# A change to a kernel

A Trainium2 kernel in Tile for eight cores. Each change is traced through the code before it is run; then its result is given, and at the end why.

## The inputs

From the reference program:

~~~python
kernel_name = 'mk_adj_resnorm_d4_adj_r2_c8d3b8'
~~~

The reference program's inputs, by name, type and shape, before any split over the cores:

~~~text
x: bfloat16 [8192, 64]
adj: bfloat16 [8192, 8192]
L0_gnn_W: bfloat16 [64, 64]
L1_gnn_t: bfloat16 [1]
L2_gnn_W_weight: bfloat16 [64, 64]
L2_gnn_W_bias: bfloat16 [64]
L3_gnn_W_gat: bfloat16 [64, 64]
L3_gnn_a_gat: bfloat16 [128, 1]
L3_gnn_w_ih_e: bfloat16 [192, 128]
L3_gnn_w_hh_e: bfloat16 [192, 64]
L3_gnn_b_ih_e: bfloat16 [192]
L3_gnn_b_hh_e: bfloat16 [192]
L3_gnn_w_ih_n: bfloat16 [192, 64]
L3_gnn_w_hh_n: bfloat16 [192, 64]
L3_gnn_b_ih_n: bfloat16 [192]
L3_gnn_b_hh_n: bfloat16 [192]
~~~

## The kernel

This version passes the check below.

~~~python
from concourse import mybir
import concourse.bass as bass
from concourse.masks import make_identity
bf = mybir.dt.bfloat16
f32 = mybir.dt.float32
ALU = mybir.AluOpType
ACTF = mybir.ActivationFunctionType
AX = mybir.AxisListType.X
EPS = 1e-5
FLOOR = 2.0 ** -63
NEG = -9000000000000000.0
GROUPS = [list(range(8))]
def input_shard_spec():
    return {
        "adj": (("core_a", "core_b", "hbm"), None),
        "x": (("core_a", "core_b", "hbm"), None),
    }
def kernel(tc, ins, outs):
    nc = tc.nc
    adj, x, out = ins["adj"], ins["x"], outs[0]
    V, S, P, T = nc.vector, nc.scalar, nc.gpsimd, nc.tensor
    adj_v = adj[:, :].rearrange("(p b) j -> b p j", b=8)
    from contextlib import ExitStack
    with ExitStack() as es:
        sb = es.enter_context(tc.sbuf_pool(name="sb", bufs=1))
        natp = es.enter_context(tc.sbuf_pool(name="natp", bufs=5))
        ps = es.enter_context(tc.psum_pool(name="ps", bufs=1))
        def bank(k, shape, dt, nm):
            return ps.tile(shape, dt, name=nm, offset=2048 * k)
        ptn = [0]
        def pt_tile(shape, dt, nm):
            ptn[0] += 1
            return bank(1 + ptn[0] % 5, shape, dt, nm)
        YG = [(b, b + 1) for b in range(8)]
        YS = [sb.tile([128, 8, 4, 64], bf, name=f"ys{h}", tag=f"e{h}") for h in range(2)]
        X2 = [sb.tile([128, 8, 4, 64], bf, name=f"x2a{h}", tag=f"x2a{h}") for h in range(2)]
        ccm = (tc.collective(
            replica_groups=GROUPS,
            shared_outs=[t[:] for t in YS + X2],
            sems=len(YG) + 3))
        cc = ccm.__enter__()
        sems = list(cc.sems)
        def bcast(dst, src, pat="R p b f -> S p R b f"):
            s = sems.pop(0)
            inc = cc.remote_dma_broadcast_einops(dst, src, remote_sem=s, repeat=pat)
            cc.wait_inc(s, inc, acquire=[dst])
        S.preload_act_table_set("natural_log_exp_and_others")
        ET = mybir.EngineType
        ms = tc.manual_schedule(engines={ET.PE, ET.DVE, ET.Activation, ET.SP, ET.Pool})
        ms.__enter__()
        xs = sb.tile([128, 8, 64], bf, name="xs", tag="xs")
        S.dma_start(out=xs[:], in_=x[:, :].rearrange("(p b) d -> p b d", b=8))
        w0 = sb.tile([64, 64], bf, name="w0")
        S.dma_start(out=w0[:], in_=ins["L0_gnn_W"][:, :])
        w2 = sb.tile([64, 64], bf, name="w2")
        w2a = sb.tile([65, 64], bf, name="w2a")
        wg = sb.tile([64, 64], bf, name="wg")
        av = sb.tile([64, 2], bf, name="av")
        wie = sb.tile([96, 2, 128], bf, name="wie")
        whh = sb.tile([96, 3, 2, 64], bf, name="whh")
        bb = sb.tile([1, 4, 192], bf, name="bb")
        dgb = sb.tile([128, 8], bf, name="dgb")
        pid = nc.sync.partition_id()
        dv = adj[:, bass.ds(pid * 1024, 1024)]
        dv = bass.AP(tensor=dv.tensor, offset=dv.offset, ap=[[8 * 8193, 128], [8193, 8]], runtime_checks=dv.runtime_checks)
        small = [(wie[:], ins["L3_gnn_w_ih_e"][:, :].rearrange("(s p) k -> p s k", p=96))]
        for k, nm in enumerate(["L3_gnn_w_hh_e", "L3_gnn_w_hh_n", "L3_gnn_w_ih_n"]):
            small.append((whh[:, k, :, :], ins[nm][:, :].rearrange("(s p) k -> p s k", p=96)))
        small += [(wg[:], ins["L3_gnn_W_gat"][:, :]),
                  (w2[:], ins["L2_gnn_W_weight"][:, :]),
                  (w2a[64:65, :], ins["L2_gnn_W_bias"][:].rearrange("(o n) -> o n", o=1)),
                  (av[:], ins["L3_gnn_a_gat"][:, 0].rearrange("(s d) -> d s", d=64))]
        for k, nm in enumerate(["L3_gnn_b_ih_e", "L3_gnn_b_hh_e", "L3_gnn_b_ih_n", "L3_gnn_b_hh_n"]):
            small.append((bb[:, k, :], ins[nm][:].rearrange("(o n) -> o n", o=1)))
        small.append((dgb[:], dv))
        nat = []
        for n in range(32):
            b, q = n // 4, n % 4
            t = natp.tile([128, 2048], bf, name="nat", tag="nat")
            nat.append(t)
            if n == 31:
                nc.sync.dma_start(out=t[:, 0:1024], in_=adj_v[b][:, 6144:7168])
                nc.sync.dma_start(out=t[:, 1024:2048], in_=adj_v[b][:, 7168:8192])
            else:
                nc.sync.dma_start(out=t[:], in_=adj_v[b][:, q * 2048:(q + 1) * 2048])
            if 3 <= n < 3 + len(small):
                nc.sync.dma_start(out=small[n - 3][0], in_=small[n - 3][1])
        ident = sb.tile([128, 128], bf, name="ident")
        make_identity(nc, ident[:])
        zero = sb.tile([128, 512], bf, name="zero", tag="zero")
        V.memset(zero[:], 0.0)
        cst = sb.tile([128, 4], f32, name="cst")
        V.memset(cst[:, 0:1], EPS * EPS / 0.81)
        V.memset(cst[:, 1:2], EPS)
        wsum = sb.tile([64, 2], f32, name="wsum")
        w0c = sb.tile([64, 64], bf, name="w0c")
        xm = sb.tile([128, 8], f32, name="xm")
        xc = sb.tile([128, 8, 64], f32, name="xc", tag="xc")
        xT = sb.tile([66, 1024], bf, name="xT", tag="xT")
        y = sb.tile([128, 8, 64], f32, name="y", tag="y")
        w2s = sb.tile([128, 64], bf, name="w2s")
        GB = [(0, 2), (2, 4), (4, 8)]
        Zg = [bank([0, 6, 7][g], [128, b1 - b0, 64], f32, f"Z{g}") for g, (b0, b1) in enumerate(GB)]
        Z = [Zg[g][:, b - b0, :] for g, (b0, b1) in enumerate(GB) for b in range(b0, b1)]
        def prep_x():
            ptx = pt_tile([64, 1024], bf, "ptx")
            for b in range(8):
                T.transpose(ptx[:, b * 128:(b + 1) * 128], xs[:, b, :], ident[:])
            V.reduce_sum(wsum[:, 0:1], w0[:], axis=AX)
            V.tensor_scalar(wsum[:, 1:2], wsum[:, 0:1], -1.0 / 64, None, ALU.mult)
            V.tensor_scalar(w0c[:], w0[:], wsum[:, 1:2], None, ALU.add)
            S.copy(xT[0:64, :], ptx[:])
        def prep_y():
            pty = pt_tile([128, 8, 64], f32, "pty")
            for b in range(8):
                T.matmul(pty[:, b, :], xT[0:64, b * 128:(b + 1) * 128], w0c[:], start=True, stop=True)
            S.copy(y[:], pty[:])
        def prep_xc():
            V.reduce_sum(xm[:], xs[:], axis=AX)
            V.tensor_scalar(xm[:], xm[:], -1.0 / 64, None, ALU.mult)
            V.tensor_tensor(xc[:], xs[:], xm[:].unsqueeze(2).to_broadcast([128, 8, 64]), ALU.add)
        def prep_z():
            for g, (b0, b1) in enumerate(GB):
                T.matmul(Zg[g][:].rearrange("p b d -> p (b d)"), ident[:], zero[:, 0:64 * (b1 - b0)], start=True,
                         stop=False, skip_group_check=True)
        def prep_w2():
            ptw = pt_tile([128, 64], bf, "ptw")
            T.transpose(ptw[0:64, :], w2[:], ident[0:64, 0:64])
            T.transpose(ptw[64:128, :], w2[:], ident[0:64, 0:64])
            S.copy(w2s[:], ptw[:])
            S.copy(w2a[0:64, :], ptw[0:64, :])
        NA, NB = 256, 194
        wp = sb.tile([96, 2, 64], bf, name="wp")
        wl = sb.tile([96, 2], f32, name="wl")
        wA = sb.tile([128, NA], bf, name="wA")
        wB = sb.tile([128, NB], bf, name="wB")
        wAn = sb.tile([128, NA], bf, name="wAn")
        wBn = sb.tile([128, NB], bf, name="wBn")
        hA = sb.tile([65, NA], bf, name="hA")
        hB = sb.tile([65, 256], bf, name="hB")
        wgT = sb.tile([64, 64], bf, name="wgT")
        whT = sb.tile([64, 3, 192], bf, name="whT")
        ga = sb.tile([1, 66], f32, name="ga")
        gb = sb.tile([1, 64], bf, name="gb")
        br = sb.tile([1, 2, 256], bf, name="br")
        bs = sb.tile([1, 2, 64], f32, name="bs")
        dia = sb.tile([128, 8], f32, name="dia")
        dpos = sb.tile([128, 8], f32, name="dpos")
        dplus = sb.tile([128, 8], f32, name="dplus")
        hd = sb.tile([128, 8], f32, name="hd")
        d1 = sb.tile([128, 8], f32, name="d1")
        mhalf = sb.tile([128, 8], f32, name="mhalf")
        def w_a():
            for t in (wp, wA, wB, hA, hB, ga, gb):
                P.memset(t[:], 0.0)
            P.memset(mhalf[:], -0.5)
        def w_a2():
            P.tensor_scalar(wl[:], wie[:, :, 63], -1.0, None, ALU.mult)
            for s in range(2):
                P.tensor_scalar(wp[:, s, 1:64], wie[:, s, 0:63], wl[:, s:s + 1], None, ALU.add)
        def w_b():
            ptp = pt_tile([64, 192], bf, "ptp")
            for s in range(2):
                T.transpose(ptp[:, s * 96:(s + 1) * 96], wp[:, s, :], ident[0:96, 0:96])
            S.copy(wA[0:64, 0:192], ptp[:])
        def w_c():
            ptg = pt_tile([64, 64], bf, "ptg")
            T.transpose(ptg[:], wg[:], ident[0:64, 0:64])
            S.copy(wgT[:], ptg[:])
        def w_d():
            pth = pt_tile([64, 3, 192], bf, "pth")
            for k in range(3):
                for s in range(2):
                    T.transpose(pth[:, k, s * 96:(s + 1) * 96], whh[:, k, s, :], ident[0:96, 0:96])
            S.copy(whT[:], pth[:])
        def w_e():
            ptA = pt_tile([64, 192], f32, "ptA")
            T.matmul(ptA[:], wgT[:], whT[:, 2, :], start=True, stop=True)
            S.copy(wB[64:128, 0:192], ptA[:])
        def w_f():
            ptB = pt_tile([1, 64], f32, "ptB")
            T.matmul(ptB[:], av[:, 0:1], wgT[:], start=True, stop=True)
            S.copy(ga[:, 1:65], ptB[:])
            P.tensor_scalar(ga[:, 65:66], ga[:, 64:65], -1.0, None, ALU.mult)
            P.tensor_scalar(gb[:, 1:64], ga[:, 1:64], ga[:, 65:66], None, ALU.add)
        def w_g():
            ptC = pt_tile([64, 2], f32, "ptC")
            T.matmul(ptC[:, 0:1], gb[:], ident[0:1, 0:1], start=True, stop=True)
            S.copy(wB[0:64, 192:193], ptC[:, 0:1])
            P.memset(wB[0:1, 193:194], 1.0)
        def w_h():
            P.tensor_scalar(wAn[:], wA[:], -1.0, None, ALU.mult)
            P.tensor_scalar(wBn[:], wB[:], -1.0, None, ALU.mult)
        def w_i(k):
            t = (hA, hB)[k]
            P.tensor_copy(t[0:64, 0:128], whT[:, k, 0:128])
            P.tensor_scalar(t[0:64, 128:192], whT[:, k, 128:192], 0.5, None, ALU.mult)
            P.tensor_copy(t[0:64, 192:256], t[0:64, 128:192])
        def w_j(k):
            P.tensor_tensor(br[:, k, 0:128], bb[:, 2 * k, 0:128], bb[:, 2 * k + 1, 0:128], ALU.add)
            P.tensor_scalar(bs[:, k, :], bb[:, 2 * k + 1, 128:192], 0.5, None, ALU.mult)
            P.tensor_copy(br[:, k, 192:256], bs[:, k, :])
            P.tensor_tensor(br[:, k, 128:192], bs[:, k, :], bb[:, 2 * k, 128:192], ALU.add)
        def w_k():
            P.tensor_copy(dia[:], dgb[:])
            P.tensor_scalar(dpos[:], dia[:], 0.0, None, ALU.is_gt)
            P.tensor_scalar(dplus[:], dia[:], 0.0, None, ALU.max)
            P.tensor_scalar(hd[:], dia[:], 0.5, None, ALU.mult)
            P.tensor_scalar(d1[:], dia[:], 1.0, None, ALU.add)
        def w_x():
            P.memset(xT[64:65, :], 1.0)
        prep = {27: w_x, 0: w_a, 7: w_a2, 9: w_b, 10: prep_w2, 11: w_c, 12: w_d, 13: w_e, 14: w_f, 15: lambda: w_i(0),
                16: w_g, 17: lambda: w_i(1), 19: lambda: w_j(0), 21: lambda: w_j(1), 23: w_h, 25: w_k}
        AT = [sb.tile([128, 8, 8, 128], bf, name=f"at{R}") for R in range(8)]
        mins = sb.tile([128, 64], f32, name="mins")
        dacc = sb.tile([128, 8, 8], f32, name="dacc")
        V.memset(dacc[:], 0.0)
        deg = sb.tile([128, 8], f32, name="deg")
        dinv = sb.tile([128, 8], f32, name="dinv")
        lnd = sb.tile([128, 8], f32, name="lnd")
        yso = sb.tile([128, 8, 64], bf, name="yso", tag="yso")
        def l0_unit(ib, jb):
            for R in range(8):
                T.matmul(Z[ib], AT[R][:, ib, jb, :], YS[jb // 4][:, R, jb % 4, :],
                         start=False, stop=False, skip_group_check=True)
        units = {}
        for ib in range(8):
            for jb in range(8):
                units[ib, jb] = max(4 * ib + 4, 4 * jb + 10)
        def emit_units(n, k, test=lambda ib, jb: True):
            av_ = sorted((ib // 2 if ib < 4 else 2, units[ib, jb], ib, jb) for ib, jb in units if units[ib, jb] <= n and test(ib, jb))
            for _, _, ib, jb in av_[:k]:
                l0_unit(ib, jb)
                del units[ib, jb]
        def deg_a(b):
            V.reduce_sum(deg[:, b:b + 1], dacc[:, b, :], axis=AX)
            V.tensor_scalar(lnd[:, b:b + 1], deg[:, b:b + 1], 1.0, FLOOR, ALU.add, ALU.max)
            S.activation(lnd[:, b:b + 1], lnd[:, b:b + 1], ACTF.Ln)
            S.activation(dinv[:, b:b + 1], lnd[:, b:b + 1], ACTF.Exp, scale=-0.5)
        def deg_b(b):
            V.scalar_tensor_tensor(dinv[:, b:b + 1], deg[:, b:b + 1], -1.0, dinv[:, b:b + 1], ALU.is_gt, ALU.mult)
            V.tensor_scalar(yso[:, b, :], y[:, b, :], dinv[:, b:b + 1], None, ALU.mult)
            bcast(YS[b // 4][:, :, b % 4:b % 4 + 1, :], yso[:, b:b + 1, :])
        dve_sum = {1, 9, 17, 25}
        pool_sum = {2, 4, 6, 8, 10, 12, 14, 16, 18, 20, 22, 24, 26, 29}
        def trans(n, r2):
            b, q = n // 4, n % 4
            t, R = nat[n], q * 2 + r2
            pt = pt_tile([128, 1024], bf, "pt")
            for k in range(8):
                T.transpose(pt[:, k * 128:(k + 1) * 128], t[:, r2 * 1024 + k:(r2 + 1) * 1024:8], ident[:])
            def evac():
                V.tensor_scalar(AT[R][:, b, :, :].rearrange("p k i -> p (k i)"), pt[:], 0.0, None,
                                ALU.add, ALU.min, accum_out=mins[:, b * 8 + R:b * 8 + R + 1])
            return evac
        def dsum(eng, n, lo, hi, slot):
            b, q = n // 4, n % 4
            o = dacc[:, b, slot:slot + 1]
            if eng is S:
                jk = sb.tile([128, 2048], bf, name="jka", tag="G1a", bufs=1)
                S.activation(jk[:, lo:hi], nat[n][:, lo:hi], ACTF.Copy, accum_out=o)
            else:
                jk = sb.tile([128, hi - lo if eng is P else 2048], bf, name="jkv", tag="jkv" if eng is V else "HTs", bufs=1)
                eng.tensor_scalar(jk[:, 0:hi - lo], nat[n][:, lo:hi], 1.0, None, ALU.mult, ALU.add, accum_out=o)
        def psum_(n):
            b, q = n // 4, n % 4
            pa = sb.tile([128, 1024], f32, name="padd", tag="usq", bufs=1)
            P.tensor_tensor(pa[:], nat[n][:, 0:1024], nat[n][:, 1024:2048], ALU.add)
            def fin():
                jk = sb.tile([128, 2048], bf, name="jka", tag="G1a", bufs=1)
                S.activation(jk[:, 0:1024], pa[:], ACTF.Copy, accum_out=dacc[:, b, q:q + 1])
            return fin
        for n in range(31):
            b, q = n // 4, n % 4
            if n == 0:
                prep_x()
            if n in prep:
                prep[n]()
            fin = psum_(n) if n in pool_sum else None
            ev = [trans(n, 0), trans(n, 1)]
            if n == 0:
                prep_z()
            if n == 1:
                prep_y()
            ev[0]()
            if q == 0 and b:
                deg_a(b - 1)
            if n == 30:
                dsum(S, n, 0, 1024, 3)
            elif fin:
                fin()
            elif n not in dve_sum:
                dsum(S, n, 0, 2048, q)
            if n == 30:
                dsum(V, n, 1024, 2048, 2)
            ev[1]()
            if q == 0 and b:
                deg_b(b - 1)
            if n in dve_sum:
                dsum(V, n, 0, 2048, q)
            if n == 2:
                prep_xc()
            emit_units(n, 2 if n < 20 else 3)
        dsum(V, 31, 0, 1024, 4)
        ev = [trans(31, 0), trans(31, 1)]
        dsum(S, 31, 1024, 1536, 5)
        dsum(V, 31, 1536, 2048, 6)
        deg_a(7)
        ev[0]()
        deg_b(7)
        ev[1]()
        for k in range(2):
            nc.sync.dma_start(out=(hA, hB)[k][64:65, :], in_=br[:, k, :])
        emit_units(99, 99, lambda ib, jb: ib < 4 and jb < 7)
        emit_units(99, 8, lambda ib, jb: jb < 7)
        x2f = sb.tile([128, 8, 64], f32, name="x2f", tag="x2f")
        x2b = sb.tile([128, 8, 64], bf, name="x2b", tag="xs")
        usq = sb.tile([128, 16, 64], f32, name="usq", tag="usq")
        u, sq = usq[:, 0:8, :], usq[:, 8:16, :]
        st = sb.tile([128, 16, 8], f32, name="st")
        def bg(ap, b0, b1):
            return ap[:, b0:b1].unsqueeze(2).to_broadcast([128, b1 - b0, 64])
        def bc(ap, h):
            return bg(ap, 4 * h, 4 * h + 4)
        for g, (b0, b1) in enumerate(GB):
            emit_units(99, 99, lambda ib, jb: b0 <= ib < b1)
            bl, gs = range(b0, b1), slice(b0, b1)
            for b in bl:
                T.matmul(Z[b], ident[:], yso[:, b, :], start=False, stop=(b == b1 - 1), skip_group_check=True)
            for b in bl:
                V.scalar_tensor_tensor(u[:, b, :], Z[b], dinv[:, b:b + 1], xc[:, b, :], ALU.mult, ALU.add)
            for b in bl:
                V.scalar_tensor_tensor(sq[:, b, :], u[:, b, :], 1.0, u[:, b, :], ALU.mult, ALU.mult,
                                       accum_out=st[:, 0, b:b + 1])
            S.activation(st[:, 1, gs], st[:, 0, gs], ACTF.Ln, scale=(0.81 + EPS) / (64 * 0.81), bias=cst[:, 0:1])
            S.activation(st[:, 2, gs], st[:, 1, gs], ACTF.Exp, scale=-0.5)
            V.tensor_tensor(x2b[:, gs, :], u[:, gs, :], bg(st[:, 2, :], b0, b1), ALU.mult)
            bcast(X2[b0 // 4][:, :, b0 % 4:b0 % 4 + b1 - b0, :], x2b[:, gs, :])
            P.tensor_tensor(x2f[:, gs, :], u[:, gs, :], bg(st[:, 2, :], b0, b1), ALU.mult)
        def new_exchange(outs_, n):
            nonlocal ccm, cc
            ccm.__exit__(None, None, None)
            ccm = tc.collective(replica_groups=GROUPS, shared_outs=[t[:] for t in outs_], sems=n)
            cc = ccm.__enter__()
            sems.extend(cc.sems)
        X3 = [sb.tile([128, 8, 4, 66], bf, name=f"x3a{h}", tag=f"e{h}") for h in range(2)]
        new_exchange(X3, 3)
        HT = [bank(2 + h, [128, 512], f32, f"HT{h}") for h in range(2)]
        HTs = sb.tile([128, 1024], bf, name="HTs", tag="HTs")
        H = [bank([1, 4][h], [128, 4, 64], f32, f"H{h}") for h in range(2)]
        x3b = sb.tile([128, 8, 66], bf, name="x3b")
        x3f = sb.tile([128, 8, 64], f32, name="x3f", tag="xc")
        P.memset(x3b[:, :, 0:1], 1.0)
        P.memset(x3b[:, :, 65:66], 0.0)
        r = sb.tile([128, 8, 64], f32, name="r", tag="y")
        bst = sb.tile([128, 8, 6], f32, name="bst")
        bmv = sb.tile([128, 8, 2], f32, name="bmv")
        def own_T(src, b0, b1, bk):
            pt = bank(bk, [64, 128 * (b1 - b0)], bf, "pto")
            for b in range(b0, b1):
                T.transpose(pt[:, (b - b0) * 128:(b - b0 + 1) * 128], src(b), ident[:])
            S.copy(xT[0:64, b0 * 128:b1 * 128], pt[:])
        order = [(R, jb) for b0, b1 in GB for R in range(8) for jb in range(b0, b1)]
        def l2_tiles(h, lo, hi):
            for n in range(lo, hi):
                R, jb = order[n]
                par = (jb % 2) * 64
                T.matmul(HT[h][par:par + 64, :], X2[jb // 4][:, R, jb % 4, :], AT[R][:, 4 * h:4 * h + 4, jb, :],
                         start=(n < 2), stop=(n >= 62))
        def l2_evac(b0, b1):
            S.copy(HTs[:, b0 * 128:b1 * 128], HT[b0 // 4][:, (b0 % 4) * 128:(b0 % 4 + b1 - b0) * 128])
        def l2_out(b0, b1):
            for b in range(b0, b1):
                o = H[b // 4][:, b % 4, :]
                T.matmul(o, xT[0:65, b * 128:(b + 1) * 128], w2a[:], start=True, stop=False)
                T.matmul(o, HTs[:, b * 128:(b + 1) * 128], w2s[:], start=False, stop=True)
        def l2_epi(b0, b1):
            hs, bl = slice(b0, b1), range(b0, b1)
            S.activation(r[:, hs, :], H[b0 // 4][:, b0 % 4:b0 % 4 + b1 - b0, :], ACTF.Relu)
            for b in bl:
                V.scalar_tensor_tensor(sq[:, b, :], r[:, b, :], 1.0, r[:, b, :], ALU.mult, ALU.mult,
                                       accum_out=st[:, 3, b:b + 1])
            V.tensor_scalar(st[:, 3, hs], st[:, 3, hs], FLOOR, None, ALU.max)
            S.activation(st[:, 4, hs], st[:, 3, hs], ACTF.Ln)
            S.activation(st[:, 5, hs], st[:, 4, hs], ACTF.Exp, scale=0.5)
            yield
            V.tensor_scalar(st[:, 5, hs], st[:, 5, hs], 1e-7, None, ALU.add)
            V.reciprocal(st[:, 6, hs], st[:, 5, hs])
            for b in bl:
                V.scalar_tensor_tensor(u[:, b, :], r[:, b, :], st[:, 6, b:b + 1], x2f[:, b, :], ALU.mult, ALU.add)
            for b in bl:
                V.bn_stats(bst[:, b, :], u[:, b, :])
            for b in bl:
                V.bn_aggr(bmv[:, b, :], bst[:, b, :])
            S.activation(st[:, 9, hs], bmv[:, hs, 1], ACTF.Ln, bias=cst[:, 1:2])
            S.activation(st[:, 10, hs], st[:, 9, hs], ACTF.Exp, scale=-0.5)
            yield
            for b in bl:
                V.tensor_scalar(x3b[:, b, 1:65], u[:, b, :], bmv[:, b, 0:1], st[:, 10, b:b + 1], ALU.subtract, ALU.mult)
            bcast(X3[b0 // 4][:, :, b0 % 4:b0 % 4 + b1 - b0, :], x3b[:, hs, :])
            P.tensor_tensor(x3d[:, hs, 0:64], x3b[:, hs, 0:64], bg(dpos, b0, b1), ALU.mult)
            P.tensor_tensor(x3d[:, hs, 64:128], x3b[:, hs, 1:65], bg(dplus, b0, b1), ALU.mult)
            P.tensor_tensor(u[:, hs, :], u[:, hs, :], bg(bmv[:, :, 0], b0, b1), ALU.subtract)
            P.tensor_tensor(x3f[:, hs, :], u[:, hs, :], bg(st[:, 10, :], b0, b1), ALU.mult)
            yield
        chunks = [(0, 4, 4, 0, 2, 4), (4, 3, 4, 1, 2, 4), (7, 1, 8, 0, 1, 7)]
        SA = [bank(c[3], [128, c[1], 128], f32, f"SA{k}") for k, c in enumerate(chunks)]
        tiles = []
        for ci, (b0, nb, nj, _, _, _) in enumerate(chunks):
            for jb in range(0, 8, nj):
                for R in range(8):
                    tiles.append((ci, R, jb, R == 0 and jb == 0, R == 7 and jb + nj == 8))
        NT = len(tiles)
        masks = {}
        def mk(i):
            if i >= NT:
                return
            ci, R, jb = tiles[i][:3]
            b0, nb, nj = chunks[ci][:3]
            m = masks[i] = natp.tile([128, nb, nj, 128], bf, name="msk", tag="nat")
            a = AT[R][:, b0:b0 + nb, jb:jb + nj, :]
            if i in act_masks:
                S.sign(m[:], a)
            else:
                V.tensor_scalar(m[:], a, 0.0, None, ALU.is_gt)
        def tl(i, lo=0, hi=None):
            ci, R, jb, f, l = tiles[i]
            b0, nb, nj = chunks[ci][:3]
            m = masks[i]
            for k in range(lo, nj if hi is None else hi):
                Xt = X3[(jb + k) // 4]
                first, last = f and k == 0, l and k == nj - 1
                T.matmul(SA[ci][0:64, :, :], Xt[:, R, (jb + k) % 4, 0:64], m[:, :, k, :], start=first, stop=last)
                T.matmul(SA[ci][64:128, :, :], Xt[:, R, (jb + k) % 4, 1:65], AT[R][:, b0:b0 + nb, jb + k, :],
                         start=first, stop=last)
        act_masks = {7, 11, 15, 18, 21, 24, 27, 30}
        x2s = lambda b: x2b[:, b, :]
        x3s = lambda b: x3b[:, b, 1:65]
        x3d = sb.tile([128, 8, 128], bf, name="x3d", tag="G1b")
        x3dT = sb.tile([128, 1024], bf, name="x3dT", tag="jkv")
        def run(g, k=99):
            for _ in range(k):
                if next(g, 1) == 1:
                    return
        own_T(x2s, 0, 2, 5)
        l2_tiles(0, 0, 8)
        own_T(x2s, 2, 4, 5)
        l2_tiles(0, 8, 32)
        own_T(x2s, 4, 8, 5)
        l2_tiles(0, 32, 64)
        for i in range(5):
            mk(i)
        l2_evac(0, 2)
        l2_tiles(1, 0, 4)
        l2_out(0, 2)
        l2_evac(2, 4)
        e = [l2_epi(0, 2), l2_epi(2, 4)]
        run(e[0], 1)
        l2_tiles(1, 4, 6)
        l2_out(2, 4)
        run(e[1], 1)
        run(e[0], 1)
        run(e[1], 1)
        run(e[0])
        run(e[1])
        l2_tiles(1, 6, 64)
        l2_evac(4, 8)
        tl(0, 0, 2)
        tl(1, 0, 2)
        l2_out(4, 8)
        e = l2_epi(4, 8)
        run(e, 1)
        for i in range(2, 5):
            tl(i, 0, 2)
        def own_T3(b0, b1):
            own_T(x3s, b0, b1, 5)
            ptd = bank(6, [128, 128 * (b1 - b0)], bf, "ptd")
            for b in range(b0, b1):
                T.transpose(ptd[:, (b - b0) * 128:(b - b0 + 1) * 128], x3d[:, b, :], ident[:])
            S.copy(x3dT[:, 128 * b0:128 * b1], ptd[:])
        OG = [sb.tile([128, 8, 4, 64], bf, name=f"oga{h}", tag=f"x2a{h}") for h in range(2)]
        trs = [sb.tile([128, 8, 128], bf, name=f"trs{k}", tag=["x2f", "trs1"][k]) for k in range(2)]
        ob = sb.tile([128, 8, 64], bf, name="ob", tag="yso")
        SAs = sb.tile([128, 1024], bf, name="SAs", tag="HTs")
        hx1 = sb.tile([128, 8, 64], f32, name="hx1", tag="y")
        G, W = {}, {}
        def l3_gates_x(ci):
            b0, nb, nj, bk, bkA, bkB = chunks[ci]
            G[ci] = bank(bkA, [128, nb, 256], f32, "gA"), bank(bkB, [128, nb, 512], f32, "gB")
            gA, gB = G[ci]
            for k in range(nb):
                bsl = slice((b0 + k) * 128, (b0 + k + 1) * 128)
                T.matmul(gB[:, k, 194:450], xT[0:65, bsl], hB[:], start=True, stop=True)
            W[ci] = sb.tile([128, 328 * nb], f32, name="G1", tag=["G1a", "G1a", "G1b"][ci])
            gi = W[ci][:, 0:192 * nb].rearrange("p (a b) -> p a b", a=nb)
            S.copy(gi, gB[:, :, 194:386])
        def l3_evac(ci):
            b0, nb = chunks[ci][:2]
            f = V.tensor_copy if ci == 2 else S.copy
            f(SAs[:, b0 * 128:(b0 + nb) * 128], SA[ci][:])
        def l3_gates(ci):
            b0, nb, nj, bk, bkA, bkB = chunks[ci]
            gA, gB = G[ci]
            for k in range(nb):
                bsl = slice((b0 + k) * 128, (b0 + k + 1) * 128)
                T.matmul(gB[:, k, 0:194], x3dT[:, bsl], wBn[:], start=True, stop=False)
                T.matmul(gB[:, k, 0:194], SAs[:, bsl], wB[:], start=False, stop=True)
            for k in range(nb):
                bsl = slice((b0 + k) * 128, (b0 + k + 1) * 128)
                T.matmul(gA[:, k, :], xT[0:65, bsl], hA[:], start=True, stop=False)
                T.matmul(gA[:, k, :], x3dT[:, bsl], wAn[:], start=False, stop=False)
                T.matmul(gA[:, k, :], SAs[:, bsl], wA[:], start=False, stop=True)
        def l3_epi(ci):
            b0, nb, nj, bk, bkA, bkB = chunks[ci]
            gA, gB = G[ci]
            cs = slice(b0, b0 + nb)
            fin = ci == 2
            go = [192 * nb]
            G1 = W[ci]
            def wt(n):
                go[0] += nb * n
                assert go[0] <= 328 * nb
                return G1[:, go[0] - nb * n:go[0]].rearrange("p (a b) -> p a b", a=nb)
            gi = G1[:, 0:192 * nb].rearrange("p (a b) -> p a b", a=nb)
            tre = trs[0][:, cs, :]
            trn = trs[1][:, cs, :]
            ne = u[:, cs, :]
            nn = sq[:, cs, :]
            hx = x3f[:, cs, :]
            ec, E, cn = wt(2), wt(2), wt(1)
            e, de, dn = wt(1), wt(64), gi[:, :, 0:64]
            V.tensor_copy(ec, gB[:, :, 192:194])
            V.scalar_tensor_tensor(e, ec[:, :, 0:1], 0.2, ec[:, :, 0:1], ALU.mult, ALU.max)
            V.tensor_scalar(E[:, :, 0:1], e, -NEG, 0.0, ALU.add, ALU.min)
            V.tensor_scalar(E[:, :, 1:2], e, -NEG, 0.0, ALU.add, ALU.max)
            S.activation(E[:, :, 0:1], E[:, :, 0:1], ACTF.Exp)
            S.activation(E[:, :, 1:2], E[:, :, 1:2], ACTF.Exp, scale=-1.0)
            S.activation(tre, gA[:, :, 0:128], ACTF.Tanh, scale=0.5)
            V.tensor_scalar(cn, ec[:, :, 1:2], -1.0, 8192.0, ALU.mult, ALU.add)
            V.tensor_scalar(ec[:, :, 1:2], ec[:, :, 1:2], 0.5, None, ALU.max)
            yield
            V.tensor_tensor(e, ec[:, :, 1:2], E[:, :, 0:1], ALU.mult)
            V.tensor_tensor(cn, cn, E[:, :, 1:2], ALU.mult)
            V.tensor_tensor(e, e, cn, ALU.add)
            V.reciprocal(e, e)
            V.tensor_tensor(e, e, E[:, :, 0:1], ALU.mult)
            for k in range(nb):
                V.scalar_tensor_tensor(gi[:, k, :], gB[:, k, 0:192], e[:, k, :], gi[:, k, :], ALU.mult, ALU.add)
            S.activation(trn, gi[:, :, 0:128], ACTF.Tanh, scale=0.5)
            yield
            V.tensor_tensor(ne, tre[:, :, 0:64], gA[:, :, 192:256], ALU.mult)
            V.tensor_tensor(ne, ne, gA[:, :, 128:192], ALU.add)
            S.activation(ne, ne, ACTF.Tanh)
            yield
            V.tensor_tensor(nn, trn[:, :, 0:64], gB[:, :, 386:450], ALU.mult)
            V.tensor_tensor(nn, nn, gi[:, :, 128:192], ALU.add)
            S.activation(nn, nn, ACTF.Tanh)
            P.tensor_tensor(de, hx, ne, ALU.subtract)
            P.tensor_tensor(de, de, tre[:, :, 64:128], ALU.mult)
            P.tensor_tensor(de, de, ne, ALU.add)
            yield
            V.tensor_tensor(dn, hx, nn, ALU.subtract)
            V.tensor_tensor(dn, dn, trn[:, :, 64:128], ALU.mult)
            yield
            V.tensor_tensor(dn, dn, nn, ALU.add)
            V.tensor_tensor(dn, dn, de, ALU.add)
            yield
            for k in range(nb):
                V.scalar_tensor_tensor(dn[:, k, :], dn[:, k, :], hd[:, b0 + k:b0 + k + 1], hx1[:, b0 + k, :], ALU.mult, ALU.add)
            for k in range(nb):
                V.bn_stats(bst[:, b0 + k, :], dn[:, k, :])
            for k in range(nb):
                V.bn_aggr(bmv[:, b0 + k, :], bst[:, b0 + k, :])
            s1 = st[:, 11, cs]
            if fin:
                S.activation(s1, bmv[:, cs, 1], ACTF.Ln, bias=cst[:, 1:2])
                S.activation(s1, s1, ACTF.Exp, scale=-0.5)
            else:
                V.tensor_scalar(s1, bmv[:, cs, 1], EPS, None, ALU.add)
                P.tensor_tensor(s1, s1, mhalf[:, 0:nb], ALU.pow)
            yield
            for k in range(nb):
                V.tensor_scalar(ob[:, b0 + k, :], dn[:, k, :], bmv[:, b0 + k, 0:1], st[:, 11, b0 + k:b0 + k + 1],
                                ALU.subtract, ALU.mult)
            b = b0
            while b < b0 + nb:
                be = min(b0 + nb, (b // 4 + 1) * 4)
                og = OG[b // 4][:, :, b % 4:b % 4 + be - b, :]
                bcast(og, ob[:, b:be, :])
                nc.sync.dma_start(out=out[:, :].rearrange("(r p b) d -> p r b d", r=8, p=128)[:, :, b:be, :], in_=og)
                b = be
            yield
        for i in range(NT):
            if i < 5:
                tl(i, 2)
            else:
                tl(i)
            mk(i + 5)
            if i < 5:
                run(e, 1)
            if i == 1:
                own_T3(0, 4)
                P.tensor_tensor(hx1[:, 0:4, :], x3f[:, 0:4, :], bc(d1, 0), ALU.mult)
            if i == 8:
                own_T3(4, 8)
                P.tensor_tensor(hx1[:, 4:8, :], x3f[:, 4:8, :], bc(d1, 1), ALU.mult)
                new_exchange(OG, 3)
            if i == 12:
                l3_gates_x(0)
            if i == 15:
                l3_evac(0)
                e0 = l3_epi(0)
            if i == 16:
                l3_gates(0)
            if 16 <= i < 31:
                run(e0, 1)
            if i == 29:
                l3_gates_x(1)
            if i == 31:
                l3_evac(1)
                e1 = l3_epi(1)
            if i == 32:
                l3_gates(1)
            if i == 35:
                l3_gates_x(2)
            if 33 <= i < 39:
                run(e1, 1)
        l3_evac(2)
        l3_gates(2)
        e2 = l3_epi(2)
        for _ in range(12):
            run(e2, 1)
            run(e1, 1)
        ms.__exit__(None, None, None)
        ccm.__exit__(None, None, None)
~~~

## The check

Each version is built for the chip and then run in the instruction-level simulator with its race detector on. The run must end, and the outputs must be finite and agree with the reference within bounds. A version can fail by a data race, a semaphore race, a deadlock, NaN or inf, wrong values, a read of memory that it has not written, or a refusal by the build. The simulator fills memory that was never written with NaN and refuses most reads of bytes that still belong to an earlier tile. Tile gives a tile its slot at its first write; tiles of one tag take their slots in the order in which the code first writes them, while other ready work may be reordered; a deadlock over slots is found when the kernel is built. The race detector takes semaphore waits and drains, with what follows from them, as order. Queue order serves between TensorE's matmuls and transposes, except in the row-tile case below; on another engine it does not order a compute instruction's write after an earlier compute instruction's read, whatever the distance. It also counts as data races, when nothing orders them, two engines on one PSUM bank and 32-partition quadrant, reads included; two matmuls from different row tiles of one tiling mode into one bank and quadrant; and two Pool instructions in which different Q7 cores both read or both write the same 16 partitions, the cores being counted from each operand's start partition. A wait on an engine's compute instruction covers its earlier compute instructions. Most reads of SBUF or PSUM bytes last written under another tensor's name are refused, padding included.

## Change 1, to the kernel above

~~~diff
--- before.py
+++ after.py
@@ -181,14 +181,15 @@
             ptB = pt_tile([1, 64], f32, "ptB")
             T.matmul(ptB[:], av[:, 0:1], wgT[:], start=True, stop=True)
             S.copy(ga[:, 1:65], ptB[:])
+        def w_f2():
             P.tensor_scalar(ga[:, 65:66], ga[:, 64:65], -1.0, None, ALU.mult)
             P.tensor_scalar(gb[:, 1:64], ga[:, 1:64], ga[:, 65:66], None, ALU.add)
         def w_g():
             ptC = pt_tile([64, 2], f32, "ptC")
             T.matmul(ptC[:, 0:1], gb[:], ident[0:1, 0:1], start=True, stop=True)
             S.copy(wB[0:64, 192:193], ptC[:, 0:1])
+        def w_h():
             P.memset(wB[0:1, 193:194], 1.0)
-        def w_h():
             P.tensor_scalar(wAn[:], wA[:], -1.0, None, ALU.mult)
             P.tensor_scalar(wBn[:], wB[:], -1.0, None, ALU.mult)
         def w_i(k):
@@ -209,8 +210,8 @@
             P.tensor_scalar(d1[:], dia[:], 1.0, None, ALU.add)
         def w_x():
             P.memset(xT[64:65, :], 1.0)
-        prep = {27: w_x, 0: w_a, 7: w_a2, 9: w_b, 10: prep_w2, 11: w_c, 12: w_d, 13: w_e, 14: w_f, 15: lambda: w_i(0),
-                16: w_g, 17: lambda: w_i(1), 19: lambda: w_j(0), 21: lambda: w_j(1), 23: w_h, 25: w_k}
+        prep = {0: w_a, 9: w_a2, 12: w_b, 10: prep_w2, 11: w_c, 13: w_d, 14: w_e, 15: w_f, 17: lambda: w_i(0),
+                18: w_f2, 19: lambda: w_i(1), 20: w_g, 21: lambda: w_j(0), 23: lambda: w_j(1), 25: w_h, 27: w_k, 28: w_x}
         AT = [sb.tile([128, 8, 8, 128], bf, name=f"at{R}") for R in range(8)]
         mins = sb.tile([128, 64], f32, name="mins")
         dacc = sb.tile([128, 8, 8], f32, name="dacc")
@@ -403,37 +404,42 @@
             P.tensor_tensor(u[:, hs, :], u[:, hs, :], bg(bmv[:, :, 0], b0, b1), ALU.subtract)
             P.tensor_tensor(x3f[:, hs, :], u[:, hs, :], bg(st[:, 10, :], b0, b1), ALU.mult)
             yield
-        chunks = [(0, 4, 4, 0, 2, 4), (4, 3, 4, 1, 2, 4), (7, 1, 8, 0, 1, 7)]
-        SA = [bank(c[3], [128, c[1], 128], f32, f"SA{k}") for k, c in enumerate(chunks)]
-        tiles = []
-        for ci, (b0, nb, nj, _, _, _) in enumerate(chunks):
+        chunks = [(0, 4, 1, 4, 0, 2, 4), (4, 2, 1, 8, 1, 2, 4), (6, 1, 2, 8, 0, 3, 6), (7, 1, 2, 8, 1, 0, 7)]
+        NC = len(chunks)
+        SA = [bank(c[4], [128, c[1], 128], f32, f"SA{k}") for k, c in enumerate(chunks)]
+        tiles, start = [], []
+        for ci, (b0, nb, nr, nj) in enumerate(c[:4] for c in chunks):
+            start.append(len(tiles))
             for jb in range(0, 8, nj):
-                for R in range(8):
-                    tiles.append((ci, R, jb, R == 0 and jb == 0, R == 7 and jb + nj == 8))
+                for R in range(0, 8, nr):
+                    tiles.append((ci, R, jb, R == 0 and jb == 0, R + nr == 8 and jb + nj == 8))
         NT = len(tiles)
         masks = {}
         def mk(i):
             if i >= NT:
                 return
-            ci, R, jb = tiles[i][:3]
-            b0, nb, nj = chunks[ci][:3]
-            m = masks[i] = natp.tile([128, nb, nj, 128], bf, name="msk", tag="nat")
-            a = AT[R][:, b0:b0 + nb, jb:jb + nj, :]
-            if i in act_masks:
-                S.sign(m[:], a)
-            else:
-                V.tensor_scalar(m[:], a, 0.0, None, ALU.is_gt)
+            ci, R0, jb = tiles[i][:3]
+            b0, nb, nr, nj = chunks[ci][:4]
+            m = masks[i] = natp.tile([128, nr, nb, nj, 128], bf, name="msk", tag="nat")
+            for r2 in range(nr):
+                a = AT[R0 + r2][:, b0:b0 + nb, jb:jb + nj, :]
+                if i in act_masks:
+                    S.sign(m[:, r2], a)
+                else:
+                    V.tensor_scalar(m[:, r2], a, 0.0, None, ALU.is_gt)
         def tl(i, lo=0, hi=None):
-            ci, R, jb, f, l = tiles[i]
-            b0, nb, nj = chunks[ci][:3]
+            ci, R0, jb, f, l = tiles[i]
+            b0, nb, nr, nj = chunks[ci][:4]
             m = masks[i]
-            for k in range(lo, nj if hi is None else hi):
-                Xt = X3[(jb + k) // 4]
-                first, last = f and k == 0, l and k == nj - 1
-                T.matmul(SA[ci][0:64, :, :], Xt[:, R, (jb + k) % 4, 0:64], m[:, :, k, :], start=first, stop=last)
-                T.matmul(SA[ci][64:128, :, :], Xt[:, R, (jb + k) % 4, 1:65], AT[R][:, b0:b0 + nb, jb + k, :],
-                         start=first, stop=last)
-        act_masks = {7, 11, 15, 18, 21, 24, 27, 30}
+            for r2 in range(nr):
+                R = R0 + r2
+                for k in range(lo, nj if hi is None else hi):
+                    Xt = X3[(jb + k) // 4]
+                    first, last = f and r2 == 0 and k == 0, l and r2 == nr - 1 and k == nj - 1
+                    T.matmul(SA[ci][0:64, :, :], Xt[:, R, (jb + k) % 4, 0:64], m[:, r2, :, k, :], start=first, stop=last)
+                    T.matmul(SA[ci][64:128, :, :], Xt[:, R, (jb + k) % 4, 1:65], AT[R][:, b0:b0 + nb, jb + k, :],
+                             start=first, stop=last)
+        act_masks = {18, 20, 22}
         x2s = lambda b: x2b[:, b, :]
         x3s = lambda b: x3b[:, b, 1:65]
         x3d = sb.tile([128, 8, 128], bf, name="x3d", tag="G1b")
@@ -485,36 +491,48 @@
         hx1 = sb.tile([128, 8, 64], f32, name="hx1", tag="y")
         G, W = {}, {}
         def l3_gates_x(ci):
-            b0, nb, nj, bk, bkA, bkB = chunks[ci]
+            b0, nb, nr, nj, bk, bkA, bkB = chunks[ci]
             G[ci] = bank(bkA, [128, nb, 256], f32, "gA"), bank(bkB, [128, nb, 512], f32, "gB")
             gA, gB = G[ci]
             for k in range(nb):
                 bsl = slice((b0 + k) * 128, (b0 + k + 1) * 128)
                 T.matmul(gB[:, k, 194:450], xT[0:65, bsl], hB[:], start=True, stop=True)
-            W[ci] = sb.tile([128, 328 * nb], f32, name="G1", tag=["G1a", "G1a", "G1b"][ci])
+            if nb > 1:
+                W[ci] = sb.tile([128, 328 * nb], f32, name="G1", tag="G1a")
+            else:
+                W[ci] = natp.tile([128, 1024], f32, name="G1", tag="nat")
             gi = W[ci][:, 0:192 * nb].rearrange("p (a b) -> p a b", a=nb)
             S.copy(gi, gB[:, :, 194:386])
+            if nb == 1:
+                T.matmul(gB[:, 0, 0:194], x3dT[:, bsl], wBn[:], start=True, stop=False)
+                T.matmul(gA[:, 0, :], xT[0:65, bsl], hA[:], start=True, stop=False)
+                T.matmul(gA[:, 0, :], x3dT[:, bsl], wAn[:], start=False, stop=False)
         def l3_evac(ci):
             b0, nb = chunks[ci][:2]
-            f = V.tensor_copy if ci == 2 else S.copy
+            f = V.tensor_copy if nb == 1 else S.copy
             f(SAs[:, b0 * 128:(b0 + nb) * 128], SA[ci][:])
         def l3_gates(ci):
-            b0, nb, nj, bk, bkA, bkB = chunks[ci]
+            b0, nb = chunks[ci][:2]
             gA, gB = G[ci]
             for k in range(nb):
                 bsl = slice((b0 + k) * 128, (b0 + k + 1) * 128)
-                T.matmul(gB[:, k, 0:194], x3dT[:, bsl], wBn[:], start=True, stop=False)
+                if nb > 1:
+                    T.matmul(gB[:, k, 0:194], x3dT[:, bsl], wBn[:], start=True, stop=False)
                 T.matmul(gB[:, k, 0:194], SAs[:, bsl], wB[:], start=False, stop=True)
             for k in range(nb):
                 bsl = slice((b0 + k) * 128, (b0 + k + 1) * 128)
-                T.matmul(gA[:, k, :], xT[0:65, bsl], hA[:], start=True, stop=False)
-                T.matmul(gA[:, k, :], x3dT[:, bsl], wAn[:], start=False, stop=False)
+                if nb > 1:
+                    T.matmul(gA[:, k, :], xT[0:65, bsl], hA[:], start=True, stop=False)
+                    T.matmul(gA[:, k, :], x3dT[:, bsl], wAn[:], start=False, stop=False)
                 T.matmul(gA[:, k, :], SAs[:, bsl], wA[:], start=False, stop=True)
+        def l3_out(b0, nb):
+            og = OG[b0 // 4][:, :, b0 % 4:b0 % 4 + nb, :]
+            bcast(og, ob[:, b0:b0 + nb, :])
+            nc.sync.dma_start(out=out[:, :].rearrange("(r p b) d -> p r b d", r=8, p=128)[:, :, b0:b0 + nb, :], in_=og)
         def l3_epi(ci):
-            b0, nb, nj, bk, bkA, bkB = chunks[ci]
+            b0, nb = chunks[ci][:2]
             gA, gB = G[ci]
             cs = slice(b0, b0 + nb)
-            fin = ci == 2
             go = [192 * nb]
             G1 = W[ci]
             def wt(n):
@@ -551,85 +569,130 @@
             V.tensor_tensor(ne, tre[:, :, 0:64], gA[:, :, 192:256], ALU.mult)
             V.tensor_tensor(ne, ne, gA[:, :, 128:192], ALU.add)
             S.activation(ne, ne, ACTF.Tanh)
+            P.tensor_tensor(de, hx, ne, ALU.subtract)
+            P.tensor_tensor(de, de, tre[:, :, 64:128], ALU.mult)
+            P.tensor_tensor(de, de, ne, ALU.add)
             yield
             V.tensor_tensor(nn, trn[:, :, 0:64], gB[:, :, 386:450], ALU.mult)
             V.tensor_tensor(nn, nn, gi[:, :, 128:192], ALU.add)
             S.activation(nn, nn, ACTF.Tanh)
-            P.tensor_tensor(de, hx, ne, ALU.subtract)
-            P.tensor_tensor(de, de, tre[:, :, 64:128], ALU.mult)
-            P.tensor_tensor(de, de, ne, ALU.add)
-            yield
-            V.tensor_tensor(dn, hx, nn, ALU.subtract)
-            V.tensor_tensor(dn, dn, trn[:, :, 64:128], ALU.mult)
-            yield
-            V.tensor_tensor(dn, dn, nn, ALU.add)
-            V.tensor_tensor(dn, dn, de, ALU.add)
-            yield
-            for k in range(nb):
-                V.scalar_tensor_tensor(dn[:, k, :], dn[:, k, :], hd[:, b0 + k:b0 + k + 1], hx1[:, b0 + k, :], ALU.mult, ALU.add)
+            P.tensor_tensor(dn, hx, nn, ALU.subtract)
+            P.tensor_tensor(dn, dn, trn[:, :, 64:128], ALU.mult)
+            P.tensor_tensor(dn, dn, nn, ALU.add)
+            P.tensor_tensor(dn, dn, de, ALU.add)
+            P.tensor_tensor(dn, dn, bg(hd, b0, b0 + nb), ALU.mult)
+            P.tensor_tensor(dn, dn, hx1[:, cs, :], ALU.add)
+            yield
             for k in range(nb):
                 V.bn_stats(bst[:, b0 + k, :], dn[:, k, :])
             for k in range(nb):
                 V.bn_aggr(bmv[:, b0 + k, :], bst[:, b0 + k, :])
             s1 = st[:, 11, cs]
-            if fin:
-                S.activation(s1, bmv[:, cs, 1], ACTF.Ln, bias=cst[:, 1:2])
-                S.activation(s1, s1, ACTF.Exp, scale=-0.5)
-            else:
-                V.tensor_scalar(s1, bmv[:, cs, 1], EPS, None, ALU.add)
-                P.tensor_tensor(s1, s1, mhalf[:, 0:nb], ALU.pow)
+            V.tensor_scalar(s1, bmv[:, cs, 1], EPS, None, ALU.add)
+            P.tensor_tensor(s1, s1, mhalf[:, 0:nb], ALU.pow)
             yield
             for k in range(nb):
                 V.tensor_scalar(ob[:, b0 + k, :], dn[:, k, :], bmv[:, b0 + k, 0:1], st[:, 11, b0 + k:b0 + k + 1],
                                 ALU.subtract, ALU.mult)
-            b = b0
-            while b < b0 + nb:
-                be = min(b0 + nb, (b // 4 + 1) * 4)
-                og = OG[b // 4][:, :, b % 4:b % 4 + be - b, :]
-                bcast(og, ob[:, b:be, :])
-                nc.sync.dma_start(out=out[:, :].rearrange("(r p b) d -> p r b d", r=8, p=128)[:, :, b:be, :], in_=og)
-                b = be
-            yield
+            l3_out(b0, nb)
+            yield
+        def l3_epi1(ci):
+            b = chunks[ci][0]
+            gA, gB = G[ci]
+            last = ci == NC - 1
+            G1 = W[ci]
+            gi, de, A1, B1, sc = G1[:, 0:192], G1[:, 192:256], G1[:, 256:320], G1[:, 320:384], G1[:, 384:392]
+            GE, dn = G1[:, 392:520], gi[:, 0:64]
+            tre, trn, ne, nn, hx = trs[0][:, b, :], trs[1][:, b, :], u[:, b, :], sq[:, b, :], x3f[:, b, :]
+            e, E0, E1, c1, c2, den = (sc[:, k:k + 1] for k in range(6))
+            ct = sc[:, 6:8]
+            hdb = hd[:, b:b + 1]
+            V.tensor_copy(ct, gB[:, 0, 192:194])
+            V.scalar_tensor_tensor(e, ct[:, 0:1], 0.2, ct[:, 0:1], ALU.mult, ALU.max)
+            V.tensor_scalar(E0, e, -NEG, 0.0, ALU.add, ALU.min)
+            V.tensor_scalar(E1, e, -NEG, 0.0, ALU.add, ALU.max)
+            V.tensor_scalar(c2, ct[:, 1:2], -1.0, 8192.0, ALU.mult, ALU.add)
+            V.tensor_scalar(c1, ct[:, 1:2], 0.5, None, ALU.max)
+            S.activation(E0, E0, ACTF.Exp)
+            S.activation(E1, E1, ACTF.Exp, scale=-1.0)
+            S.activation(tre, gA[:, 0, 0:128], ACTF.Tanh, scale=0.5)
+            V.tensor_tensor(c1, c1, E0, ALU.mult)
+            V.scalar_tensor_tensor(den, E1, c2, c1, ALU.mult, ALU.add)
+            yield
+            V.tensor_tensor(ne, tre[:, 0:64], gA[:, 0, 192:256], ALU.mult)
+            V.reciprocal(den, den)
+            V.tensor_tensor(ne, ne, gA[:, 0, 128:192], ALU.add)
+            V.tensor_tensor(den, den, E0, ALU.mult)
+            S.activation(ne, ne, ACTF.Tanh)
+            V.scalar_tensor_tensor(gi, gB[:, 0, 0:192], den, gi, ALU.mult, ALU.add)
+            S.activation(trn, gi[:, 0:128], ACTF.Tanh, scale=0.5)
+            yield
+            P.tensor_tensor(de, hx, ne, ALU.subtract)
+            P.tensor_tensor(de, de, tre[:, 64:128], ALU.mult)
+            P.tensor_tensor(de, de, ne, ALU.add)
+            V.tensor_tensor(nn, trn[:, 0:64], gB[:, 0, 386:450], ALU.mult)
+            V.tensor_tensor(B1, trn[:, 64:128], hx, ALU.mult)
+            V.tensor_tensor(nn, nn, gi[:, 128:192], ALU.add)
+            S.activation(nn, nn, ACTF.Tanh)
+            if last:
+                S.preload_act_table_set("natural_log_exp_and_others")
+            yield
+            V.tensor_scalar(A1, trn[:, 64:128], -1.0, hdb, ALU.mult, ALU.mult)
+            V.tensor_scalar(A1, A1, hdb, None, ALU.add)
+            V.tensor_tensor(B1, B1, de, ALU.add)
+            V.scalar_tensor_tensor(B1, B1, hdb, hx1[:, b, :], ALU.mult, ALU.add)
+            yield
+            V.tensor_tensor(dn, nn, A1, ALU.mult)
+            V.tensor_tensor(dn, dn, B1, ALU.add)
+            V.bn_stats(bst[:, b, :], dn)
+            V.bn_aggr(bmv[:, b, :], bst[:, b, :])
+            s1 = st[:, 11, b:b + 1]
+            if last:
+                S.activation(s1, bmv[:, b, 1:2], ACTF.Ln, bias=cst[:, 1:2])
+                S.activation(s1, s1, ACTF.Exp, scale=-0.5)
+            else:
+                V.tensor_scalar(s1, bmv[:, b, 1:2], EPS, None, ALU.add)
+                P.tensor_tensor(s1, s1, mhalf[:, 0:1], ALU.pow)
+            yield
+            V.tensor_scalar(ob[:, b, :], dn, bmv[:, b, 0:1], s1, ALU.subtract, ALU.mult)
+            l3_out(b, 1)
+            yield
+        steps = {}
+        def at(i, *fs):
+            steps.setdefault(i, []).extend(fs)
+        ep = {}
+        def st_(ci, k=1):
+            def f():
+                if ci not in ep:
+                    ep[ci] = (l3_epi if chunks[ci][1] > 1 else l3_epi1)(ci)
+                run(ep[ci], k)
+            return f
+        def hx1_(h):
+            P.tensor_tensor(hx1[:, 4 * h:4 * h + 4, :], x3f[:, 4 * h:4 * h + 4, :], bc(d1, h), ALU.mult)
+        for i in range(5):
+            at(i, lambda: run(e, 1))
+        at(1, lambda: own_T3(0, 4), lambda: hx1_(0))
+        at(8, lambda: own_T3(4, 8), lambda: hx1_(1), lambda: new_exchange(OG, 4))
+        at(12, lambda: l3_gates_x(0))
+        at(15, lambda: l3_evac(0))
+        at(16, lambda: l3_gates(0))
+        for i in range(17, 21):
+            at(i, st_(0))
+        at(23, lambda: l3_evac(1))
+        at(24, st_(0), lambda: l3_gates_x(1), lambda: l3_gates(1), st_(1))
+        at(25, st_(1), st_(0))
+        at(26, st_(1), lambda: l3_gates_x(2))
+        at(27, st_(1), lambda: l3_evac(2))
+        at(28, lambda: l3_gates(2), st_(2))
+        at(29, st_(2), st_(1))
+        at(30, st_(2), st_(1), lambda: l3_gates_x(3))
+        at(31, st_(2), lambda: l3_evac(3), lambda: l3_gates(3), st_(2), st_(3), st_(2), st_(3), st_(2))
         for i in range(NT):
-            if i < 5:
-                tl(i, 2)
-            else:
-                tl(i)
+            tl(i, 2 if i < 5 else 0)
             mk(i + 5)
-            if i < 5:
-                run(e, 1)
-            if i == 1:
-                own_T3(0, 4)
-                P.tensor_tensor(hx1[:, 0:4, :], x3f[:, 0:4, :], bc(d1, 0), ALU.mult)
-            if i == 8:
-                own_T3(4, 8)
-                P.tensor_tensor(hx1[:, 4:8, :], x3f[:, 4:8, :], bc(d1, 1), ALU.mult)
-                new_exchange(OG, 3)
-            if i == 12:
-                l3_gates_x(0)
-            if i == 15:
-                l3_evac(0)
-                e0 = l3_epi(0)
-            if i == 16:
-                l3_gates(0)
-            if 16 <= i < 31:
-                run(e0, 1)
-            if i == 29:
-                l3_gates_x(1)
-            if i == 31:
-                l3_evac(1)
-                e1 = l3_epi(1)
-            if i == 32:
-                l3_gates(1)
-            if i == 35:
-                l3_gates_x(2)
-            if 33 <= i < 39:
-                run(e1, 1)
-        l3_evac(2)
-        l3_gates(2)
-        e2 = l3_epi(2)
+            for f in steps.get(i, []):
+                f()
         for _ in range(12):
-            run(e2, 1)
-            run(e1, 1)
+            st_(3)()
         ms.__exit__(None, None, None)
         ccm.__exit__(None, None, None)
~~~

### Trace

1. Inventory, in the diff's order.
   - Prep hunk: `w_f` is split into `w_f` and `w_f2`, and the memset of `wB[0:1, 193:194]` moves into `w_h`. The `prep` slots are renumbered.
   - Chunk hunk: four chunks replace three, with a new field `nr`. Masks become `[128, nr, nb, nj, 128]` under tag `nat`, `act_masks` is `{18, 20, 22}`, and the SA tiles sit in banks 0, 1, 0, 1.
   - Gate hunk: `W[ci]` takes tag `G1a` (pool `sb`) for nb > 1 and tag `nat` for nb == 1. Three matmuls move into `l3_gates_x` for nb == 1.
   - `l3_epi` is re-cut into fewer segments, with the tail work on Pool. `l3_epi1` and `l3_out` are new.
   - Driver: a `steps` table decides what follows `tl(i)` and `mk(i + 5)`, and `new_exchange(OG, 4)` takes 4 semaphores.

2. Prep order. Does any reader now come before its writer? `w_a` at 0 zeroes `wp, wA, wB, hA, hB, ga, gb`. `w_a2` at 9 precedes `w_b` at 12. `w_c` (11) and `w_d` (13) precede `w_e` (14), and `w_f` is at 15. `w_f2` at 18 reads `ga` after `w_f` and precedes `w_g` at 20. `w_h` at 25 reads `wA` and `wB` after all their writers, its own memset coming first. `w_i` at 17 and 19 reads `whT` from 13. `dgb` is the 13th small load, issued at n = 15, and is read at 27. `w_x` at 28 precedes the layer-2 reads of row 64. All closed.

3. Tile list. Chunk 0: jb in {0, 4} by 8 R is 16 tiles (0..15). Chunk 1: nj 8, 8 tiles (16..23). Chunk 2: R in 0, 2, 4, 6, 4 tiles (24..27). Chunk 3: 28..31. NT = 32. The mask bytes are 4·4·128·2 = 4096, 2·8·128·2 = 4096 and 2·1·8·128·2 = 4096, the same as `nat`. A narrow `W` of 1024 f32 is also 4096. The slot size is unchanged.

4. PSUM banks. Chunk 0: gA in banks 2-3, gB in 4-7. Chunk 1: gA 2, gB 4-5. Chunk 2: gA 3, gB 6. Chunk 3: gA 0, gB 7. SA0 is evacuated at 15 and SA2 opens bank 0 at tile 24. SA1 is evacuated at 23 and SA3 opens bank 1 at tile 28. SA2 is evacuated at 27, before chunk 3's gA at 30. Chunk 0's last gB read is `nn` in its fourth segment, at step 20, before chunk 1's gates at 24. No bank is taken before its last user in program order.

5. Semaphores: `l3_out` is reached once per chunk, so there are 4 broadcasts against `new_exchange(OG, 4)`. That count agrees.

6. Segments of the new `l3_epi`, by yield: (1) up to `ec` max, (2) up to `trn`, (3) `ne` and `de`, (4) `nn` and the Pool chain on `dn`, (5) `bn_stats`, `bn_aggr` and `s1`, (6) `ob` from `dn`, then `l3_out`. The driver runs `st_(0)` at 17, 18, 19 and 20 (segments 1-4), at 24 (segment 5), and at 25 after `st_(1)` (segment 6).

7. Does `W[1]` get its slot? `W[0]` and `W[1]` both come from `sb.tile([128, 328 * nb], f32, name="G1", tag="G1a")`, and `sb` has `bufs=1`: one slot. The first write of `W[1]` is `S.copy(gi, gB[:, :, 194:386])` in `l3_gates_x(1)` at step 24. It needs `W[0]` released, that is, after `W[0]`'s last accessor. That accessor is segment 6 of chunk 0, `V.tensor_scalar(ob[:, b0 + k, :], dn[:, k, :], ...)`, with `dn = gi[:, :, 0:64]` inside `W[0]`. It is written at step 25.

8. What stands on VectorE between them? At 24, after `l3_gates(1)`, `st_(1)` emits `V.tensor_copy(ec, gB[:, :, 192:194])`, where `ec = wt(2)` lies in `W[1]`. It cannot run before `W[1]` holds the slot. It also reads columns that the `l3_gates(1)` matmuls write, in a bank that the blocked `S.copy` reads first. At 25, `st_(1)` adds segment 2, and only then does `st_(0)` emit the `ob` read. The kernel is under `tc.manual_schedule(engines={ET.PE, ET.DVE, ET.Activation, ET.SP, ET.Pool})`, so DVE keeps the written order; the Trainium skill calls the VectorE queue strict FIFO. The cycle: `S.copy` into `W[1]` waits for the `ob` read of `W[0]`; the `ob` read stands behind `V.tensor_copy(ec, ...)`; that copy waits for the `S.copy`.

9. Could `W[0]` be released earlier? In the old code the run of `e0` from i = 16 finished all its segments by i = 24, before `l3_gates_x(1)` at 29, so the single slot was free. Here segment 6 is deliberately placed after, and it really reads `W[0]`: `dn` is no copy. The cycle stands.

10. Narrow `W[2]`. `l3_gates_x(2)` runs at 26, after `mk(31)`. Live `nat` tiles are then masks 27, 28, 29, 30 and 31: all five slots. `W[2]`'s `S.copy` needs mask 27's release, by `tl(27)` on TensorE. But right behind that `S.copy`, `l3_gates_x` emits `T.matmul(gB[:, 0, 0:194], x3dT[:, bsl], wBn[:], start=True, ...)` into the bank that the copy reads. The bank rule makes it wait for the copy, and `tl(27)` is behind it on TensorE; the Trainium skill says matmuls start and complete in program order. That is a second cycle of the same sort, independent of the first.

11. `W[3]` at step 30 comes after `tl(28)`, by which time a further slot is free, so no extra cycle arises there. The other new operands (Pool on SBUF only, `bg(hd, ...)`, 1-column scalars) read SBUF bytes that are already written, and no GpSimd operand is in PSUM.

12. Weighing: the `G1a` cycle at step 24 is met first and does not depend on timing; the `nat` cycle at 26 follows. No race, wrong value or space fault was found before them. The forecast is a deadlock over slots, found while the kernel is being built. The remaining doubt is how strictly the manual schedule keeps the written order.

Verdict before the run: it deadlocks (chance of passing: 7 in 100).

### Result

The version deadlocked.

~~~text
concourse.bass_interp.DeadlockException: Deadlock detected!
Tile G1_2448 (needed by I-2449, InstTensorCopy from kernel.py::505) is waiting for a slot of tag 'G1a' of pool 'sb' (bufs=1); all of that tag's slots are held by G1_2162.
If the tiles on a line above must be live at the same time, raise bufs= for their tag or give some of them another tag.
Core 0, ins I-2450, InstMatmult from kernel.py::520 deadlocked waiting for instruction I-2449, InstTensorCopy from kernel.py::505 to complete in instruction I-2450
Core 0, ins I-2451, InstMatmult from kernel.py::521 deadlocked waiting for instruction I-2449, InstTensorCopy from kernel.py::505 to complete in instruction I-2451
Core 0, ins I-2451, InstMatmult from kernel.py::521 deadlocked waiting for instruction I-2450, InstMatmult from kernel.py::520 to start in instruction I-2451
Core 0, ins I-2452, InstMatmult from kernel.py::520 deadlocked waiting for instruction I-2449, InstTensorCopy from kernel.py::505 to complete in instruction I-2452
Core 0, ins I-2452, InstMatmult from kernel.py::520 deadlocked waiting for instruction I-2451, InstMatmult from kernel.py::521 to start in instruction I-2452
Core 0, ins I-2453, InstMatmult from kernel.py::521 deadlocked waiting for instruction I-2449, InstTensorCopy from kernel.py::505 to complete in instruction I-2453
Core 0, ins I-2453, InstMatmult from kernel.py::521 deadlocked waiting for instruction I-2451, InstMatmult from kernel.py::521 to start in instruction I-2453
Core 0, ins I-2453, InstMatmult from kernel.py::521 deadlocked waiting for instruction I-2452, InstMatmult from kernel.py::520 to start in instruction I-2453
Core 0, ins I-2454, InstMatmult from kernel.py::525 deadlocked waiting for instruction I-2453, InstMatmult from kernel.py::521 to start in instruction I-2454
Core 0, ins I-2455, InstMatmult from kernel.py::526 deadlocked waiting for instruction I-2454, InstMatmu
~~~

## Trying a fix

Steps 7 to 9 hold: `G1_2448` is `W[1]`, `G1_2162` is `W[0]`, and I-2449 at line 505 is the blocked `S.copy`. Both wide tiles must live together, so `W[1]` needs another tag. Step 10's `nat` cycle also holds: `l3_gates_x(2)` must follow `tl(27)`.

~~~diff
--- before.py
+++ after.py
@@ -499,5 +499,5 @@
                 T.matmul(gB[:, k, 194:450], xT[0:65, bsl], hB[:], start=True, stop=True)
             if nb > 1:
-                W[ci] = sb.tile([128, 328 * nb], f32, name="G1", tag="G1a")
+                W[ci] = sb.tile([128, 262 * nb], f32, name="G1", tag=["G1a", "G1b"][ci])
             else:
                 W[ci] = natp.tile([128, 1024], f32, name="G1", tag="nat")
@@ -538,5 +538,5 @@
             def wt(n):
                 go[0] += nb * n
-                assert go[0] <= 328 * nb
+                assert go[0] <= 262 * nb
                 return G1[:, go[0] - nb * n:go[0]].rearrange("p (a b) -> p a b", a=nb)
             gi = G1[:, 0:192 * nb].rearrange("p (a b) -> p a b", a=nb)
@@ -682,6 +682,6 @@
         at(24, st_(0), lambda: l3_gates_x(1), lambda: l3_gates(1), st_(1))
         at(25, st_(1), st_(0))
-        at(26, st_(1), lambda: l3_gates_x(2))
-        at(27, st_(1), lambda: l3_evac(2))
+        at(26, st_(1))
+        at(27, st_(1), lambda: l3_gates_x(2), lambda: l3_evac(2))
         at(28, lambda: l3_gates(2), st_(2))
         at(29, st_(2), st_(1))
~~~

`G1b` is free once `own_T3(4, 8)` has read `x3d` at step 8. The wide tiles use 192 + 70 = 262 floats per block, so the largest `G1a` tile falls from 5248 to 4192 bytes while the largest `G1b` tile grows from 2048 to 2096. At 27, mask 27's release gives `W[2]` its slot, and `W[3]` still finds one at 30. What remains is a fault that the deadlock hid, perhaps in `l3_epi1` or the second table preload. A pass is likelier than not. Chance of passing: 77 in 100.

The patched version passed the check.

The run confirms that the two edits together pass; the patched version was not run on a chip. Each wait is cured, with overlapped epilogues kept; given up is one step's head start for `l3_gates_x(2)`. The `nat` move was not tested alone, so its need is traced, not proven. "Both wide tiles must live together" holds only while the overlap is kept: writing chunk 0's segment 6 before `l3_gates_x(1)` at step 24 would break the first cycle with the one tag. Likewise "must follow `tl(27)`" is too strong: leaving the early narrow matmuls in `l3_gates` would break that cycle too. The 262 floats fit the `wt` calls.

## Why change 1 failed

The rule, from the check's text and the message, is that a tag with one slot admits its next tile only after the earlier one's last access, so under a kept engine order neither that access nor anything it waits for may stand, on its engine, behind an instruction that waits for the new tile, directly or through another engine. The original kernel shared `G1a` safely because all of chunk 0's epilogue was written by i = 24, before `l3_gates_x(1)` at 29.

On a chip. The build stops while the instructions are being ordered, so no program exists and nothing reaches a chip.

The trace in hindsight. The forecast was right, and for the right cause: steps 7 and 8 decided it, and step 9 closed the way out by showing that the late reader really uses `W[0]`. The doubt in step 12, how strictly the written order is kept, is settled by the result for this cycle. Step 10's second cycle never showed in a message, since the first one stopped the build and the patched version moves `l3_gates_x(2)` behind `tl(27)`. The reading of the code supports it, but no run isolates it.

To carry over. When a change moves the first write of a tile whose tag has no free slot, find the earlier tile that it must replace. Check that no access of that tile, and nothing such an access waits for, stands on an in-order engine behind an instruction that waits for the new tile, directly or through another engine.
